# A change to a kernel

A Trainium2 kernel in raw Bass. Each change is traced through the code before it is run; then its result is given, and at the end why.

## The inputs

From the reference program:

~~~python
kernel_name = 'mk_adaln_ffn_d2_seqx_r4_fc2c5a'
~~~

The reference program's inputs, by name, type and shape:

~~~text
x: float32 [128, 64, 256]
cond_1024: float32 [128, 256]
L0_cond_W: float32 [256, 512]
L0_cond_b: float32 [256]
L0_cond_alpha: float32 [256]
L0_ffn_clip_x: float32 [1]
L0_ffn_clip_down: float32 [1]
L0_ffn_w_gate: float32 [704, 256]
L0_ffn_w_up: float32 [704, 256]
L0_ffn_w_down: float32 [256, 704]
L1_cond_w_q: float32 [256, 256]
L1_cond_b_q: float32 [256]
L1_cond_w_k: float32 [256, 256]
L1_cond_b_k: float32 [256]
L1_cond_w_v: float32 [256, 256]
L1_cond_b_v: float32 [256]
L1_cond_w_o: float32 [256, 256]
L1_cond_b_o: float32 [256]
L1_cond_w_f1: float32 [256, 1024]
L1_cond_b_f1: float32 [1024]
L1_cond_w_f2: float32 [1024, 256]
L1_cond_b_f2: float32 [256]
L1_cond_w_ada: float32 [256, 1536]
L1_cond_b_ada: float32 [1536]
L1_ffn_weight: float32 [256, 256]
L1_ffn_bias: float32 [256]
~~~

## The kernel

This version passes the check below. Parts that the changes do not touch are left out, as marked.

~~~python
import math
from contextlib import ExitStack
import numpy as np
import concourse.bass as bass
from concourse import mybir
F32 = mybir.dt.float32
BF16 = mybir.dt.bfloat16
I32 = mybir.dt.int32
I8 = mybir.dt.int8
F8 = mybir.dt.float8e4
ALU = mybir.AluOpType
ACT = mybir.ActivationFunctionType
AX = mybir.AxisListType
P = 128
B, T, D = 128, 64, 256
C = D // P
ROWS = B * T
INNER = 704
IC = -(-INNER // P)
FF = 1024
FC = FF // P
HEADS, HD = 16, 16
PAIRS = HEADS // 2
NG = 16
GR = ROWS // NG
GT = GR // P
GB = GR // T
BLK = 32
NBLK = D // BLK
EPAIRS = GB // 2
# ... lines 31 to 34 left out
MAX_TANH = float(np.float32(1.0 - 1e-5))
CLIP = math.atanh(MAX_TANH)
# ... lines 37 to 48 left out
class Chain:
    def __init__(self, eng, sem, base=0):
        self.eng, self.sem, self.base, self.n = eng, sem, base, 0
    def add(self, ins):
        ins.then_inc(self.sem, 1)
        self.n += 1
    def wait(self, back=0):
        self.eng.wait_ge(self.sem, self.base + (self.n - back))
    def do(self, ins):
        self.add(ins)
        self.wait()
# ... lines 60 to 74 left out
def recurrence(nc, dr, k):
# ... lines 76 to 80 left out
    with ctx:
# ... lines 82 to 155 left out
        def _(sp):
# ... lines 157 to 181 left out
            for n in range(T // H):
                half = n % 2
# ... lines 184 to 203 left out
                        last = nc.tensor.transpose(gsum[0][half][:, at:at + P], w0[:, oc, ic * P:(ic + 1) * P], k["ident"][:, :])
# ... lines 205 to 207 left out
                last = nc.tensor.transpose(gsum[1][0][:, cc * P:(cc + 1) * P], cond[:, cc * P:(cc + 1) * P], k["ident"][:, :])
# ... lines 209 to 223 left out
            def transpose(t):
                if t % H == 0:
                    pe.wait_ge(x_loaded[(t % U) // H], (t // U + 1) * 16)
                if t >= 2:
                    pe.wait_ge(xt_ready, t - 1)
                for c in range(C):
                    last = nc.tensor.transpose(xps[t % 2][:, c * P:(c + 1) * P], xrow[:, t % U, c * P:(c + 1) * P], k["ident"][:, :])
                last.then_inc(x_turned, 1)
# ... lines 232 to 253 left out
                        last = nc.tensor.transpose(turned[0][:, cc * D + rc * P:cc * D + (rc + 1) * P], wmq[:, rc, cc * P:(cc + 1) * P], k["ident"][:, :])
# ... lines 255 to 417 left out
                nc.vector.tensor_reduce(out=k["mask"][:, a:a + 1], in_=k["ident"][:, :].rearrange("p (g a d) -> p g a d", a=2, d=HD)[:, :, a, :],
                                        axis=AX.XY, op=ALU.add).then_inc(fold_step, 1)
# ... lines 420 to 474 left out
def hidden(nc, dr, k):
    ctx = ExitStack()
    with ctx:
# ... lines 478 to 572 left out
            nc.tensor.transpose(pg[0][:, 0:P], wide[:, :], k["ident"][:, :]).then_inc(turned, 1)
# ... lines 574 to 598 left out
            nc.tensor.transpose(pg[0][:, 0:P], wide[:, :], k["ident"][:, :]).then_inc(turned, 1)
        @block.scalar
        def _(act):
# ... lines 602 to 611 left out
            for g in range(NG):
                for j in range(IC):
# ... lines 614 to 618 left out
                    if j in BY_POOL:
                        if g >= 1:
                            act.wait_ge(pool_hid, (g - 1) * len(BY_POOL) + BY_POOL.index(j) + 1)
                        nc.scalar.activation(up[:, BY_POOL.index(j), :], pu[n % NB][:, :], ACT.Copy,
                                             scale=k["wxscale"][:, IC + j:IC + j + 1]).then_inc(up_ready, 1)
# ... lines 624 to 683 left out
def ffn(nc, dr, k):
    ctx = ExitStack()
    with ctx:
# ... lines 687 to 784 left out
        def _(pe):
# ... lines 786 to 789 left out
                    last = nc.tensor.transpose(pmt[:, D + rc * P:D + (rc + 1) * P], f1[:, f % 2, rc, :], k["ident"][:, :])
# ... lines 791 to 798 left out
            for n in range(NG):
                for half in range(2):
# ... lines 801 to 803 left out
                    for r in range(2):
                        rows = slice((2 * half + r) * P, (2 * half + r + 1) * P)
# ... lines 806 to 824 left out
                    last = nc.tensor.matmul(pmt[h * T:(h + 1) * T, v * T:(v + 1) * T], mvt[:, :, v], k["ident"][:, :].rearrange("p (m h) -> p h m", h=2)[:, h, :],
                                            start=True, stop=True)
# ... lines 827 to 857 left out
        def _(pool):
# ... lines 859 to 865 left out
            def add_x(n, half):
# ... lines 867 to 869 left out
                rows = xout[:, n % 3, 2 * half:2 * half + 2, :]
# ... lines 871 to 879 left out
        def _(dve):
# ... lines 881 to 909 left out
            for n in range(NG + 3):
                if n >= 3 and n % 2 and (n - 3) // 2 < FC:
                    add_bias((n - 3) // 2)
                if n == 4:
                    dve.wait_ge(b1_loaded, 16)
                    nc.vector.tensor_tensor_reduce(out=junkb[:, :], in0=b1c[:, :], in1=b1c[:, :], scale=1.0, scalar=0.0, op0=ALU.mult, op1=ALU.add,
                                                   accum_out=bsq[:, :]).then_inc(bsq_ready, 1)
# ... lines 917 to 937 left out
class NormScales:
# ... lines 939 to 993 left out
    def vector_norm(self, dve):
        nc, k, t = self.nc, self.k, self.v
        mean, scale, shift = k["mv"][:, self.cols, 0], k["ln"][:, self.cols, 0], k["ln"][:, self.cols, 1]
# ... lines 997 to 1030 left out
        self.first, self.parts, self.ones, self.eps2 = tiles["first"], tiles["parts"], tiles["ones"], tiles["eps2"]
        self.bmax, self.brec, self.junk, self.sc = tiles["bmax"], tiles["brec"], tiles["junk"], tiles["sc"]
        self.fT, self.fW, self.fM = tiles["fT"], tiles["fW"], tiles["fM"]
        self.S = {n: t[:, :] for n, t in self.sc.items()}
    def x1_row(self, g, j):
        return self.k["x1"][:, g * GT + j, :]
MLP_SMALL = ("un2", "lu", "ru", "su", "quad", "q2", "lq", "rq", "s1", "yn2", "ly", "ry", "sy", "sy2", "an2", "am2", "xa",
# ... lines 1038 to 1044 left out
class MlpOnPool:
# ... lines 1046 to 1048 left out
        pool, S, s = self.pool, self.z.S, self.s
# ... lines 1050 to 1054 left out
        pool, S, s = self.pool, self.z.S, self.s
# ... lines 1056 to 1058 left out
        pool.tensor_scalar(S["sy"], S["ry"], CLIP, 1.0, ALU.mult, ALU.min).then_inc(s["sy_ready"], 1)
    def scaled_norms(self, g):
        pool, S, s = self.pool, self.z.S, self.s
# ... lines 1062 to 1069 left out
        pool, S, s, sq = self.pool, self.z.S, self.s, self.k["sq"]
# ... lines 1071 to 1080 left out
    def gate_step(self, g):
        pool, S, s, sq = self.pool, self.z.S, self.s, self.k["sq"]
        ps = Small(self.nc, Chain(pool, s["pool_gate"], 8 * g))
        pool.wait_ge(s["pool_pre"], 4 * (g + 1))
        if g >= 1:
            pool.wait_ge(s["pool_top"], g)
            pool.wait_ge(s["mob_ready"], g)
        pool.wait_ge(s["act_tail"], 8 * g + 6)
        ps.tt(S["th"], S["om"], S["inv"], ALU.mult)
        ps.tt(S["den"], sq[:, g * GT:(g + 1) * GT, 0], S["th"], ALU.mult)
        ps.tt(S["den"], S["den"], S["xs"], ALU.add)
        ps.tt(S["den"], S["den"], S["th"], ALU.mult)
        ps.c.wait()
        pool.tensor_scalar(S["den"], S["den"], 1.0, EPS, ALU.add, ALU.max).then_inc(s["den_ready"], 1)
        ps.c.add(pool.tensor_tensor(S["top"], S["xs"], S["th"], ALU.add))
        ps.c.add(pool.tensor_tensor(S["k"], S["w"], S["th"], ALU.mult))
        ps.tt(S["top"], S["top"], S["th"], ALU.mult)
        ps.ts(S["top"], S["top"], 1.0, 1.0, ALU.mult, ALU.add)
        assert ps.c.n == 8
    def factors(self, g):
        pool, S, s = self.pool, self.z.S, self.s
# ... lines 1102 to 1107 left out
        pool.tensor_tensor(S["A"], S["top"], S["iden"], ALU.mult).then_inc(s["pool_top"], 1)
# ... lines 1109 to 1119 left out
        pool.tensor_tensor(self.blocks(z.q0), self.blocks(z.x2), self.spread(z.brec), ALU.mult, saturate=False).then_inc(s["v_ready"], 1)
# ... lines 1121 to 1142 left out
                last = nc.tensor.transpose(z.fT[:, c * GR + j * P:c * GR + (j + 1) * P], z.u[g % 2][:, j, c * P:(c + 1) * P], k["ident"][:, :])
# ... lines 1144 to 1169 left out
                last = nc.tensor.transpose(z.fM[:, c * GR + j * P:c * GR + (j + 1) * P], z.xd[:, j, c * P:(c + 1) * P], k["ident"][:, :])
# ... lines 1171 to 1180 left out
class MlpOnScalar:
# ... lines 1182 to 1184 left out
        nc, act, z, s, S = self.nc, self.act, self.z, self.s, self.z.S
# ... lines 1186 to 1197 left out
        nc, act, s, S = self.nc, self.act, self.s, self.z.S
# ... lines 1199 to 1204 left out
    def norms_y(self, g):
        nc, act, z, s, S = self.nc, self.act, self.z, self.s, self.z.S
        if g == 0 and self.t:
            act.wait_ge(self.t["pv_ready"], NG * EPAIRS)
        for j in range(GT):
# ... lines 1210 to 1212 left out
            nc.scalar.activation(z.junk[2], z.y2[:, j, :], ACT.Square, accum_out=z.sc["yn2"][:, j:j + 1]).then_inc(s["yn_ready"], 1)
        act.wait_ge(s["yn_ready"], (g + 1) * GT)
        if g >= 1:
            act.wait_ge(s["sy_ready"], g)
# ... lines 1217 to 1219 left out
    def norms_a(self, g):
        nc, act, z, s = self.nc, self.act, self.z, self.s
        act.wait_ge(s["a_ready"], g + 1)
        for j in range(GT):
# ... lines 1224 to 1227 left out
            nc.scalar.activation(z.junk[1], z.a[g % 2][:, j, :], ACT.Square, accum_out=z.sc["an2"][:, j:j + 1]).then_inc(s["an_ready"], 1)
    def tanh_parts(self, g):
        nc, act, z, s, S = self.nc, self.act, self.z, self.s, self.z.S
# ... lines 1231 to 1241 left out
    def inverse(self, g):
        nc, act, s, S = self.nc, self.act, self.s, self.z.S
        act.wait_ge(s["den_ready"], g + 1)
        if g >= 1:
            act.wait_ge(s["mob_ready"], g)
# ... lines 1247 to 1250 left out
    def scaled_u(self, g):
        nc, act, z, s = self.nc, self.act, self.z, self.s
        act.wait_ge(s["su_ready"], g + 1)
        for j in range(GT):
            nc.scalar.activation(z.u[g % 2][:, j, :], z.u[g % 2][:, j, :], ACT.Copy, scale=z.sc["su"][:, j:j + 1]).then_inc(s["us_ready"], 1)
    def turned_u(self, g):
        nc, act, z, s = self.nc, self.act, self.z, self.s
        act.wait_ge(s["utp_ready"], g + 1)
        if g >= 1:
            act.wait_ge(s["w_ready"], g * GT)
        elif self.t:
            act.wait_ge(self.t["qkv_ready"], NG * GT)
        for c in range(C):
            nc.scalar.activation(z.ut[:, c, :], z.fT[:, c * GR:(c + 1) * GR], ACT.Copy).then_inc(s["ut_ready"], 1)
    def scaled_a(self, g):
        nc, act, z, s = self.nc, self.act, self.z, self.s
        act.wait_ge(s["mob_ready"], g + 1)
        act.wait_ge(s["xa_ready"], (g + 1) * GT)
        for j in range(GT):
            nc.scalar.activation(z.a[g % 2][:, j, :], z.a[g % 2][:, j, :], ACT.Copy, scale=z.sc["B"][:, j:j + 1]).then_inc(s["ab_ready"], 1)
    def turned_xd(self, g):
# ... lines 1272 to 1275 left out
        elif self.t:
            act.wait_ge(self.t["score_ready"], NG * EPAIRS)
        for c in range(C):
            nc.scalar.activation(z.xdt[:, c, :], z.fM[:, c * GR:(c + 1) * GR], ACT.Copy).then_inc(s["xdt_ready"], 1)
class MlpOnVector:
# ... lines 1281 to 1298 left out
    def modulate(self, g):
        nc, dve, z, s = self.nc, self.dve, self.z, self.s
        u = z.u[g % 2]
        dve.wait_ge(s["xh_ready"], (g + 1) * GT)
        dve.wait_ge(s["sc_loaded"], (g + 1) * 32)
        nc.vector.tensor_tensor(u, u, z.scb[:, :, :], ALU.mult).then_inc(s["um_ready"], 1)
    def quads(self, g):
        nc, dve, k, z, s, S = self.nc, self.dve, self.k, self.z, self.s, self.z.S
        for j in range(GT):
# ... lines 1308 to 1312 left out
            nc.vector.tensor_tensor_reduce(out=z.junk[4], in0=z.fW[:, j, D:2 * D], in1=z.u[g % 2][:, j, :], scale=1.0, scalar=0.0,
                                           op0=ALU.mult, op1=ALU.add, accum_out=z.sc["quad"][:, j:j + 1]).then_inc(s["quad_ready"], 1)
# ... lines 1315 to 1318 left out
    def outer(self, g):
        nc, dve, k, z, s, S = self.nc, self.dve, self.k, self.z, self.s, self.z.S
        dve.wait_ge(s["act_q"], 2 * (g + 1))
        if g >= 1:
            dve.wait_ge(s["y2_ready"], g * GT)
        nc.vector.tensor_scalar(S["s1"], S["rq"], CLIP, 1.0, ALU.mult, ALU.min).then_inc(s["s1_ready"], 1)
        dve.wait_ge(s["s1_ready"], g + 1)
        if g >= 1:
            dve.wait_ge(s["a_ready"], g)
            dve.wait_ge(s["yn_ready"], g * GT)
        elif self.t:
            dve.wait_ge(self.t["qk_ready"], NG * GT)
            dve.wait_ge(self.t["ysq_ready"], NG * GT)
            dve.wait_ge(self.t["vbd_ready"], NG * 4)
        for j in range(GT):
            nc.vector.scalar_tensor_tensor(z.y2[:, j, :], z.fW[:, j, 0:D], z.sc["s1"][:, j:j + 1], k["b2"][:, :], ALU.mult, ALU.add).then_inc(s["y2_ready"], 1)
    def gated(self, g):
        nc, dve, z, s = self.nc, self.dve, self.z, self.s
        dve.wait_ge(s["y2_ready"], (g + 1) * GT)
        dve.wait_ge(s["gb_loaded"], (g + 1) * 32)
# ... lines 1339 to 1341 left out
    def gate_sums(self, g):
        nc, dve, z, s = self.nc, self.dve, self.z, self.s
        dve.wait_ge(s["a_ready"], g + 1)
        for j in range(GT):
# ... lines 1346 to 1349 left out
            nc.vector.tensor_tensor_reduce(out=z.junk[3], in0=z.a[g % 2][:, j, :], in1=z.x1_row(g, j), scale=2.0, scalar=0.0,
                                           op0=ALU.mult, op1=ALU.add, accum_out=z.sc["xa"][:, j:j + 1]).then_inc(s["xa_ready"], 1)
    def moved(self, g):
        nc, dve, z, s = self.nc, self.dve, self.z, self.s
        if g >= 1:
            dve.wait_ge(s["v_ready"], g)
        elif self.t:
            dve.wait_ge(self.t["qbd_loaded"], NG * 64)
        dve.wait_ge(s["pool_top"], g + 1)
        for j in range(GT):
            dve.wait_ge(s["ab_ready"], g * GT + j + 1)
            nc.vector.scalar_tensor_tensor(z.x2[:, j, :], z.x1_row(g, j), z.sc["A"][:, j:j + 1], z.a[g % 2][:, j, :], ALU.mult, ALU.add).then_inc(s["x2_ready"], 1)
# ... lines 1362 to 1374 left out
    def result(self, g):
        nc, dve, z, s = self.nc, self.dve, self.z, self.s
        for h in range(2):
            dve.wait_ge(s["mx_ready"], 2 * g + h + 1)
            if h == 0:
# ... lines 1380 to 1382 left out
                elif self.t:
                    dve.wait_ge(self.t["score_ready"], NG * EPAIRS)
# ... lines 1385 to 1408 left out
def attention_mlp(nc, dr, k, out):
    ctx = ExitStack()
    with ctx:
# ... lines 1412 to 1422 left out
        qk = m.sb("qk", [P, GT, 2 * D])
        qt = m.sb("qt", [P, C, GR])
        qbd = m.sb("qbd", [P, C, 4, GR])
        kpar = m.sb("kpar", [P, C, GB, 2, T])
# ... lines 1427 to 1430 left out
        ot = m.sb("ot", [P, C, GB, T])
        yo = m.sb("yo", [P, GT, D])
        a = m.sb("a", [P, GT, D])
        gb = m.sb("gb", [P, GT, D])
        xb = m.sb("xb", [P, GT, D])
        junk1 = m.sb("junk1", [P, D], BF16)
        junk2 = m.sb("junk2", [P, D], BF16)
# ... lines 1438 to 1440 left out
        NH = GT * 3 * HEADS
# ... lines 1442 to 1444 left out
        fac = m.sb("fac", [P, 3 * GT, HEADS])
        eps2 = m.sb("eps2", [P, 1])
        sc = {n: m.sb("s_" + n, [P, GT]) for n in ("un2", "lu", "ru", "su", "yn2", "ly", "ry", "sy", "sy2", "an2", "am2", "xa", "la", "rn", "n", "e", "l1", "inv", "ld", "iden",
                                                    "num", "den", "th", "k", "A", "B")}
        S = {n: t[:, :] for n, t in sc.items()}
        fA = m.ps("fA", [P, 1024])
        fB = m.ps("fB", [P, 1024])
        bank = m.ps("bk", [P, GT, 512])
# ... lines 1453 to 1460 stand in the diff
        for tag in ("_x", "_a", "_b"):
            s.update({n + tag: m.sem(n + tag) for n in NORM_SIGNALS})
        N = ROWS // P
        def rows4(flat, at):
            return flat[:, at:at + GT * D].rearrange("p (j d) -> p j d", d=D)
        flat_o = o[:, :, :].rearrange("p e d -> p (e d)")
        rden = o[:, :, :].rearrange("p (n e) d -> p n (e d)", e=2)
        flat_ot = ot[:, :, :, :].rearrange("p c e t -> p (c e t)")
# ... lines 1469 to 1471 left out
        flat_qk = qk[:, :, :].rearrange("p j w -> p (j w)")
# ... lines 1473 to 1477 left out
        flat_kpar = kpar[:, :, :, :, :].rearrange("p c e a t -> p (c e a t)")
        flat_vbd = vbd[:, :, :, :, :].rearrange("p j h q w -> p (j h q w)")
        z = MlpTiles(k, u=(u[:, :, :], xf[:, :, :]), a=(rows4(flat_y, GT * D), rows4(flat_y, 2 * GT * D)), scb=scb[:, :, :], shb=shb[:, :, :],
# ... lines 1481 to 1486 left out
                     sc={n: m.sb("z_" + n, [P, GT]) for n in MLP_SMALL}, fT=fA, fW=bank, fM=fB)
# ... lines 1488 to 1494 left out
        def once(stage, g):
            if 0 <= g < NG and (stage.__func__, g) not in issued:
                issued.add((stage.__func__, g))
                stage(g)
# ... lines 1499 to 1506 left out
        def by_batch(x):
            return x.rearrange("p (b t) -> p b t", t=T)
        @block.sync
        def _(sp):
# ... lines 1511 to 1543 left out
            for i in range(NG + 1):
                head, front, mid, tail = stages(i)
# ... lines 1546 to 1552 left out
                if i == NG:
                    sp.wait_ge(s["hs_ready"], NG * GT)
# ... lines 1555 to 1559 left out
                if front:
                    sp.wait_ge(s["qts_ready"], (i + 1) * C)
# ... lines 1562 to 1566 left out
                if mid:
                    if i >= 2:
                        sp.wait_ge(s["x1_ready"], (i - 1) * GT)
                    sp.dma_start(xb[:, :, :], row_group(k["x_dram"], i - 1)).then_inc(s["xb_loaded"], 16)
            sp.wait_ge(s["score_ready"], NG * EPAIRS)
# ... lines 1572 to 1583 left out
        def _(pool):
            clear(pool, k["spent"])
            start = Chain(pool, s["pool_start"])
            for t, v in ((eps2[:, :], EPS * EPS), (ones[:, :], 1.0)):
# ... lines 1588 to 1593 left out
            pool.memset(sc["e"][:, 0:1], 0.0).then_inc(s["const_ready"], 1)
# ... lines 1595 to 1602 left out
                pool.wait_ge(s["um_ready"], g + 1)
                pool.wait_ge(s["sh_loaded"], (g + 1) * 32)
                pool.tensor_tensor(u[:, :, :], u[:, :, :], shb[:, :, :], ALU.add).then_inc(s["u_ready"], 1)
            def clip_u(g):
                pool.wait_ge(s["act_u"], 2 * (g + 1))
# ... lines 1608 to 1613 stand in the diff
                ps.tt(S["sy2"], S["sy"], S["sy"], ALU.mult)
                pool.wait_ge(s["an_ready"], (g + 1) * GT)
                if g >= 1:
                    pool.wait_ge(s["act_tail"], 8 * g - 2)
                ps.tt(S["am2"], S["sy2"], S["an2"], ALU.mult, s["am_ready"])
            def gate_step(i):
                g = i - 2
                ps = Small(nc, Chain(pool, s["pool_tail"], g * 13 + 1))
                pool.wait_ge(s["act_tail"], 8 * g + 6)
                pool.wait_ge(s["xa_ready"], (g + 1) * GT)
                ps.ts(S["num"], S["e"], -1.0, 1.0, ALU.mult, ALU.add)
                ps.tt(S["th"], S["num"], S["inv"], ALU.mult)
                ps.tt(S["k"], S["th"], S["rn"], ALU.mult)
                ps.tt(S["th"], S["th"], S["th"], ALU.mult)
                ps.tt(S["k"], S["k"], S["sy"], ALU.mult)
                ps.tt(S["num"], S["k"], S["xa"], ALU.mult)
                ps.ts(S["num"], S["num"], 2.0, 1.0, ALU.mult, ALU.add)
                ps.tt(S["den"], k["sq"][:, g * GT:(g + 1) * GT, 0], S["th"], ALU.mult)
                ps.tt(S["den"], S["den"], S["num"], ALU.add)
                ps.c.wait()
                pool.tensor_scalar(S["den"], S["den"], EPS, 0.0, ALU.max, ALU.add).then_inc(s["den_ready"], 1)
                ps.tt(S["num"], S["num"], S["th"], ALU.add)
                ps.tt(S["k"], S["k"], k["sq"][:, g * GT:(g + 1) * GT, 1], ALU.mult)
                ps.c.wait()
                pool.wait_ge(s["act_tail"], 8 * g + 8)
                ps.tt(S["A"], S["num"], S["iden"], ALU.mult)
                ps.tt(S["B"], S["k"], S["iden"], ALU.mult, s["mob_ready"])
                assert ps.c.n == 12
# ... lines 1642 to 1644 left out
            start.do(pool.memset(headsum[0:T, 0:HD], 1.0))
            pool.memset(headsum[T:2 * T, HD:2 * HD], 1.0).then_inc(s["zero_ready"], 1)
            pool.wait_ge(s["zero_ready"], 1)
            clip_u(0)
            for i in range(NG + 1):
                head, front, mid, tail = stages(i)
# ... lines 1651 to 1682 stand in the diff
                once(second.scaled_norms, i - 2)
                once(second.products, i - 4)
                once(second.clip_u, i)
                once(second.prepared, i - 2)
                once(second.gate_step, i - 2)
                once(second.quotients, i - 3)
                once(second.factors, i - 2)
                if i == 1:
                    scaled_norms(NG - 1)
                    gate_step(NG + 1)
                once(second.clip_y, i - 1)
        @block.tensor
        def _(pe):
            second = MlpOnTensor(nc, pe, k, z, zs, s)
            def turn_x(g):
                pe.wait_ge(s["u_ready"], g + 1)
                if g >= 1:
                    pe.wait_ge(s["y_ready"], g * GT - 1)
                for c in range(C):
                    for j in range(GT):
                        last = nc.tensor.transpose(fA[:, c * GR + j * P:c * GR + (j + 1) * P], u[:, j, c * P:(c + 1) * P], k["ident"][:, :])
                last.then_inc(s["xt_ready"], 1)
            def turn(i):
                head, front, mid, tail = stages(i)
# ... lines 1707 to 1713 stand in the diff
                        for c in range(C):
                            for r in range(2):
                                rows, at = slice(r * T, (r + 1) * T), (e % 2 * C + c) * 2 * T
                                last = nc.tensor.matmul(bk[r][:, at:at + 2 * T], kpar[rows, c, e, :, :].rearrange("p a t -> p (a t)"),
                                                        qbd[rows, c, 2 * r:2 * r + 2, e * T:(e + 1) * T], start=True, stop=True)
                    last.then_inc(s["score_ready"], 1)
                def values(n):
                    if n == 0:
                        pe.wait_ge(s["vbd_ready"], i * 4)
                    if n >= 2:
                        pe.wait_ge(s["o_ready"], (i - 1) * EPAIRS + n - 1)
                    pe.wait_ge(s["exp_ready"], (i - 1) * EPAIRS + n + 1)
                    for h in range(2):
                        for c in range(C):
                            for q in range(4):
                                x = h * C + c
                                nc.tensor.matmul(bk[2 + n % 2][VW * q:VW * (q + 1), x * T:(x + 1) * T], vbd[:, n, h, 4 * c + q, :],
                                                 pt_pairs[n % 2][:, q // 2, x, q % 2, :], start=True, stop=True)
                    for q in range(4):
                        last = nc.tensor.matmul(bk[2 + n % 2][VW * q:VW * (q + 1), VALS:2 * VALS], headsum[:, :],
                                                pt_pairs[n % 2][:, q // 2, :, q % 2, :], start=True, stop=True)
                    last.then_inc(s["pv_ready"], 1)
                def products(j):
                    if j == 0:
                        pe.wait_ge(s["ut_ready"], (i + 1) * C)
                    if j == 1 and i >= 2:
                        pe.wait_ge(s["yo_ready"], (i - 1) * C)
                    if j >= 2:
                        pe.wait_ge(s["y_ready"], i * GT + (j - 1))
                    dst = (fA, fB)[j % 2]
# ... lines 1744 to 1748 left out
                if front:
                    products(0)
                if mid:
                    scores(0)
                if front:
                    products(1)
                if mid:
                    values(0)
                if front:
                    products(2)
                if mid:
# ... lines 1760 to 1804 stand in the diff
                turn(i)
            for i in range(NG + 5):
                once(second.mixed, i - 5)
                once(second.wide, i - 1)
                once(second.turn_xd, i - 4)
                once(second.turn_u, i)
        @block.scalar
        def _(act):
# ... lines 1813 to 1818 left out
            def squares_u(g):
                act.wait_ge(s["u_ready"], g + 1)
                for j in range(GT):
                    if g >= 1 or j:
                        act.wait_ge(s["un_ready"], g * GT + j)
                    nc.scalar.activation(junk1[:, :], u[:, j, :], ACT.Square, accum_out=sc["un2"][:, j:j + 1]).then_inc(s["un_ready"], 1)
            def turned_u(g):
                act.wait_ge(s["xt_ready"], g + 1)
                if g >= 1:
                    act.wait_ge(s["qkv_ready"], g * GT)
                for c in range(C):
                    nc.scalar.activation(ut[:, c, :], fA[:, c * GR:(c + 1) * GR], ACT.Copy).then_inc(s["ut_ready"], 1)
            def norms_u(g):
                act.wait_ge(s["un_ready"], (g + 1) * GT)
                if g >= 1:
                    act.wait_ge(s["su_ready"], g)
                c = Chain(act, s["act_u"], 2 * g)
                c.do(nc.scalar.activation(S["lu"], S["un2"], ACT.Ln, bias=eps2[:, 0:1]))
# ... lines 1837 to 1842 stand in the diff
                        act.wait_ge(s["hs_ready"], i * GT + (j - 1))
                    nc.scalar.activation(ysq[:, j % 2, :], y[:, j, :], ACT.Square).then_inc(s["ysq_ready"], 1)
                def exponentials(n):
                    act.wait_ge(s["score_ready"], (i - 1) * EPAIRS + (n + 1))
                    if n >= 2:
                        act.wait_ge(s["pv_ready"], (i - 1) * EPAIRS + (n - 1))
                    nc.scalar.activation(pt[n % 2], bank[:, 0:2, :].rearrange("p r n -> p (r n)"), ACT.Exp, scale=1.0 / math.sqrt(HD)).then_inc(s["exp_ready"], 1)
                def inverse_sums(n):
                    act.wait_ge(s["pv_ready"], (i - 1) * EPAIRS + (n + 1))
                    nc.scalar.activation(rden[:, n, :], bk[2 + n % 2][:, VALS:2 * VALS], ACT.Ln).then_inc(s["dln_ready"], 1)
                    act.wait_ge(s["dln_ready"], (i - 1) * EPAIRS + (n + 1))
                    nc.scalar.activation(rden[:, n, :], rden[:, n, :], ACT.Exp, scale=-1.0).then_inc(s["rden_ready"], 1)
                g = i - 2
                c = Chain(act, s["act_tail"], 8 * g)
                def norms_a():
                    for j in range(GT):
# ... lines 1859 to 1864 left out
                        nc.scalar.activation(junk3[:, :], a[:, j, :], ACT.Square, accum_out=sc["an2"][:, j:j + 1]).then_inc(s["an_ready"], 1)
                def tanh_parts():
                    act.wait_ge(s["am_ready"], g + 1)
                    if g >= 1:
                        act.wait_ge(s["mob_ready"], g)
                    c.do(nc.scalar.activation(S["la"], S["am2"], ACT.Ln, bias=eps2[:, 0:1]))
                    c.add(nc.scalar.activation(S["rn"], S["la"], ACT.Exp, scale=-0.5))
                    c.do(nc.scalar.activation(S["n"], S["la"], ACT.Exp, scale=0.5))
                    c.do(nc.scalar.activation(S["e"], S["n"], ACT.Exp, scale=-2.0))
                    c.do(nc.scalar.activation(S["l1"], S["e"], ACT.Ln, bias=ones[:, 0:1]))
                    c.add(nc.scalar.activation(S["inv"], S["l1"], ACT.Exp, scale=-1.0))
                def inverse():
                    act.wait_ge(s["den_ready"], g + 1)
                    c.do(nc.scalar.activation(S["ld"], S["den"], ACT.Ln))
                    c.add(nc.scalar.activation(S["iden"], S["ld"], ACT.Exp, scale=-1.0))
                def scaled_a():
                    act.wait_ge(s["mob_ready"], g + 1)
                    for j in range(GT):
                        nc.scalar.activation(x1_row(g, j), a[:, j, :], ACT.Copy, scale=sc["B"][:, j:j + 1]).then_inc(s["ab_ready"], 1)
                if i == NG + 1:
# ... lines 1885 to 1912 stand in the diff
                if front:
                    act.wait_ge(s["tot_ready"], i + 1)
                    nc.scalar.activation(rnh[:, :], hsum[:, :], ACT.Ln, bias=eps2[:, 0:1]).then_inc(s["lnh_ready"], 1)
                    act.wait_ge(s["lnh_ready"], i + 1)
                    nc.scalar.activation(rnh[:, :], rnh[:, :], ACT.Exp, scale=-0.5).then_inc(s["rn_ready"], 1)
                if i == NG:
                    once(second.scaled_u, 0)
                if mid:
                    exponentials(3)
# ... lines 1922 to 1937 stand in the diff
                    for c_ in range(C):
                        act.wait_ge(s["qkt_ready"], i * (2 * C) + (c_ + 1))
# ... lines 1940 to 1947 stand in the diff
                                                 scale=k["mask"][:, par:par + 1]).then_inc(s["kpar_ready"], 1)
# ... lines 1949 to 1967 stand in the diff
            for i in range(NG + 1):
                turn(i)
            last_gate = turn(NG + 1)
            for i in range(NG + 5):
# ... lines 1972 to 1984 left out
                once(second.turned_u, i - 1)
# ... lines 1986 to 1995 left out
        def _(dve):
# ... lines 1997 to 2002 left out
            def modulate(g):
                dve.wait_ge(s["xhat_ready"], (g + 1) * GT)
                dve.wait_ge(s["sc_loaded"], (g + 1) * 32)
                nc.vector.tensor_tensor(u[:, :, :], u[:, :, :], scb[:, :, :], ALU.mult).then_inc(s["um_ready"], 1)
            def turn(i):
                head, front, mid, tail = stages(i)
                def gated():
                    dve.wait_ge(s["yo_ready"], (i - 1) * C)
                    dve.wait_ge(s["gb_loaded"], (i - 1) * 32)
                    dve.wait_ge(s["xb_loaded"], (i - 1) * 16)
                    if i >= 3:
                        dve.wait_ge(s["ab_ready"], (i - 2) * GT)
                    nc.vector.tensor_tensor(a[:, :, :], yo[:, :, :], gb[:, :, :], ALU.mult).then_inc(s["a_ready"], 1)
                    dve.wait_ge(s["a_ready"], i - 1)
                    for j in range(GT):
                        if i >= 3 or j:
                            dve.wait_ge(s["xa_ready"], (i - 2) * GT + j)
                        nc.vector.tensor_tensor_reduce(out=junk4[:, :], in0=a[:, j, :], in1=xb[:, j, :], scale=1.0, scalar=0.0,
                                                       op0=ALU.mult, op1=ALU.add, accum_out=sc["xa"][:, j:j + 1]).then_inc(s["xa_ready"], 1)
                def product(j):
                    dst = (fA, fB)[j % 2]
                    if j == 0:
                        dve.wait_ge(s["su_ready"], i + 1)
                        if mid:
                            dve.wait_ge(s["vbd_ready"], i * 4)
                    dve.wait_ge(s["qkv_ready"], i * GT + (j + 1))
                    nc.vector.scalar_tensor_tensor(y[:, j, :], dst[:, 0:QKV], sc["su"][:, j:j + 1], k["bqkv"][:, :], ALU.mult, ALU.add).then_inc(s["y_ready"], 1)
                def head_norms(j):
                    dve.wait_ge(s["ysq_ready"], i * GT + (j + 1))
                    nc.vector.tensor_reduce(out=hsum[:, j * 3 * HEADS:(j + 1) * 3 * HEADS], in_=ysq[:, j % 2, :].rearrange("p (h d) -> p h d", d=HD),
                                            axis=AX.X, op=ALU.add).then_inc(s["hs_ready"], 1)
                def outputs(n):
                    dve.wait_ge(s["rden_ready"], (i - 1) * EPAIRS + (n + 1))
                    nc.vector.tensor_tensor(ot[:, :, 2 * n:2 * n + 2, :].rearrange("p c e t -> p e c t"),
                                            bk[2 + n % 2][:, 0:VALS].rearrange("p (e c t) -> p e c t", c=C, t=T),
                                            rden[:, n, :].rearrange("p (e c t) -> p e c t", c=C, t=T), ALU.mult).then_inc(s["o_ready"], 1)
                def moved():
                    for j in range(GT):
                        dve.wait_ge(s["ab_ready"], (i - 2) * GT + (j + 1))
                        nc.vector.scalar_tensor_tensor(x1_row(i - 2, j), xb[:, j, :], sc["A"][:, j:j + 1], x1_row(i - 2, j), ALU.mult, ALU.add).then_inc(s["x1_ready"], 1)
                def moments():
                    for j in range(GT):
                        dve.wait_ge(s["x1_ready"], (i - 2) * GT + (j + 1))
# ... lines 2046 to 2051 left out
                if i == NG + 1:
                    return {"gated": gated, "moved": moved, "moments": moments}
                if front:
                    product(0)
                if tail:
                    gated()
                if i == NG:
                    once(second.norm, 0)
                    once(second.modulate, 0)
# ... lines 2061 to 2066 stand in the diff
                if i == NG - 1:
                    scales_a.vector_squares(dve)
# ... lines 2069 to 2076 stand in the diff
                    head_norms(3)
                    dve.wait_ge(s["hs_ready"], (i + 1) * GT)
                    nc.vector.tensor_reduce(out=hsum[:, NH:], in_=hsum[:, 0:NH].rearrange("p (v h) -> p v h", h=HEADS), axis=AX.X, op=ALU.add).then_inc(s["tot_ready"], 1)
                if mid:
                    outputs(1)
                if i == NG - 1:
                    scales_a.vector_quotient(dve)
                if front:
                    dve.wait_ge(s["rn_ready"], i + 1)
                    nc.vector.tensor_scalar(sb[:, :], rnh[:, NH:], CLIP * TO_HEADS, TO_HEADS, ALU.mult, ALU.min).then_inc(s["sb_ready"], 1)
# ... lines 2087 to 2095 stand in the diff
                    once(second.norm, 1)
                    once(second.modulate, 1)
# ... lines 2098 to 2103 stand in the diff
                                dve.wait_ge(s["fac_ready"], i + 1)
                                if i == 0:
                                    dve.wait_ge(s["zero_ready"], 1)
                                if mid:
                                    dve.wait_ge(s["pv_ready"], i * EPAIRS)
                            nc.vector.tensor_tensor(vbd[w, :, h, :, a_ * HD:(a_ + 1) * HD],
# ... lines 2110 to 2115 stand in the diff
                        if i >= 2 and c == 0:
                            dve.wait_ge(s["a_ready"], i - 1)
                            dve.wait_ge(s["yn_ready"], (i - 1) * GT)
                        nc.vector.scalar_tensor_tensor(yo[:, 2 * c:2 * c + 2, :], fB[:, c * 512:(c + 1) * 512].rearrange("p (j d) -> p j d", j=2), FROM_HEADS,
                                                       k["bo"][:, :].unsqueeze(1).broadcast_to([P, 2, D]), ALU.mult, ALU.add).then_inc(s["yo_ready"], 1)
                if tail:
# ... lines 2122 to 2128 left out
            modulate(0)
# ... lines 2130 to 2160 left out
def build(nc, dr, out):
    ctx = ExitStack()
    with ctx:
        def keep(name, shape, dt=F32):
            return ctx.enter_context(nc.sbuf_tensor("k_" + name, shape, dt))
        N = ROWS // P
# ... lines 2167 to 2181 left out
        with ExitStack() as layer0:
# ... lines 2183 to 2193 left out
            with nc.sbuf_tensor("k_hs", [P, NG, C, GR], F32) as hs:
                k["hs"] = hs
                recurrence(nc, dr, k)
                with nc.sbuf_tensor("k_own", [P, 5, IC, GR], F32) as own:
# ... lines 2198 to 2200 left out
        with nc.sbuf_tensor("k_x1", [P, N, D], F32) as x1:
# ... lines 2202 to 2222 left out
~~~

## The check

Each version is built for the chip and then run in the instruction-level simulator with its race detector on. The run must end, and the outputs must be finite and agree with the reference within bounds. A version can fail by a data race, a semaphore race, a deadlock, NaN or inf, wrong values, a read of memory that it has not written, or a refusal by the build. The simulator fills memory that was never written with NaN and refuses most reads of bytes that still belong to an earlier tile. The race detector takes semaphore waits and drains, with what follows from them, as order. Queue order serves between TensorE's matmuls and transposes, except in the row-tile case below; on another engine it does not order a compute instruction's write after an earlier compute instruction's read, whatever the distance. It also counts as data races, when nothing orders them, two engines on one PSUM bank and 32-partition quadrant, reads included; two matmuls from different row tiles of one tiling mode into one bank and quadrant; and two Pool instructions in which different Q7 cores both read or both write the same 16 partitions, the cores being counted from each operand's start partition. A wait on an engine's compute instruction covers its earlier compute instructions. Most reads of SBUF or PSUM bytes last written under another tensor's name are refused, padding included.

## Change 1, to the kernel above

~~~diff
--- before.py
+++ after.py
@@ -1453,8 +1453,8 @@
         bk = [bank[:, i, :] for i in range(GT)]
         names = ("xf_loaded", "xb_loaded", "gb_loaded", "sc_loaded", "sh_loaded", "qbd_loaded", "pool_start", "const_ready", "pool_tail", "act_tail", "act_u", "act_y",
                  "xhat_ready", "um_ready", "u_ready", "xt_ready", "ut_ready", "un_ready", "su_ready", "qkv_ready",
-                 "y_ready", "ysq_ready", "hs_ready", "tot_ready", "lnh_ready", "rn_ready", "sb_ready", "fac_ready", "qk_ready",
-                 "vbd_ready", "qkt_ready", "qts_ready", "kpar_ready", "xs_ready", "score_ready", "exp_ready", "pv_ready", "rden_ready",
+                 "y_ready", "ysq_ready", "hs_ready", "tot_ready", "lnh_ready", "rn_ready", "sb_ready", "fac_ready", "qk_ready", "qk_dve", "kpar_dve",
+                 "vbd_ready", "qkt_ready", "qts_ready", "kpar_ready", "score_ready", "exp_ready", "pv_ready", "rden_ready",
                  "o_ready", "dln_ready", "yop_ready", "yo_ready", "yn_ready", "sy_ready", "a_ready", "an_ready", "am_ready",
                  "xa_ready", "den_ready", "mob_ready", "ab_ready", "x1_ready", "bst_ready", "mv_ready", "zero_ready")
         s = {n: m.sem(n) for n in names}
@@ -1608,6 +1608,11 @@
                 if g >= 1:
                     pool.wait_ge(s["y_ready"], g * GT)
                 pool.tensor_scalar(S["su"], S["ru"], CLIP, 1.0, ALU.mult, ALU.min).then_inc(s["su_ready"], 1)
+            def scaled_y(i):
+                pool.wait_ge(s["act_y"], 2 * i)
+                if i >= 2:
+                    pool.wait_ge(s["mob_ready"], i - 1)
+                pool.tensor_scalar(S["sy"], S["ry"], CLIP, 1.0, ALU.mult, ALU.min).then_inc(s["sy_ready"], 1)
             def scaled_norms(g):
                 ps = Small(nc, Chain(pool, s["pool_tail"], g * 13))
                 pool.wait_ge(s["sy_ready"], g + 1)
@@ -1651,32 +1656,26 @@
                 if head:
                     norm(i + 1)
                 if tail:
+                    scaled_y(i - 1)
                     scaled_norms(i - 2)
-                    gate_step(i)
                 if head:
                     shift(i + 1)
+                if tail:
+                    gate_step(i)
                 if front:
                     pool.wait_ge(s["fac_ready"], i + 1)
                     if i >= 1:
                         pool.wait_ge(s["qkt_ready"], i * 2 * C)
-                    for j in range(GT):
+                    for j in range(GT // 2):
                         pool.tensor_tensor(qk[:, j, :].rearrange("p (h d) -> p h d", d=HD), y[:, j, 0:2 * D].rearrange("p (h d) -> p h d", d=HD),
                                            fac[:, 3 * j:3 * j + 2, :].rearrange("p q h -> p (q h)").unsqueeze(2).broadcast_to([P, 2 * HEADS, HD]),
                                            ALU.mult).then_inc(s["qk_ready"], 1)
                 if i == NG:
                     once(second.clip_u, 0)
-                if tail:
-                    pool.wait_ge(s["ab_ready"], (i - 1) * GT)
-                    pool.wait_ge(s["xs_ready"], (i - 1) * GT)
-                    rows = k["x1"][:, (i - 2) * GT:(i - 1) * GT, :]
-                    pool.tensor_tensor(rows, rows, xb[:, :, :], ALU.add).then_inc(s["x1_ready"], GT)
                 if head:
                     clip_u(i + 1)
-                if mid:
-                    pool.wait_ge(s["act_y"], 2 * i)
-                    if i >= 2:
-                        pool.wait_ge(s["mob_ready"], i - 1)
-                    pool.tensor_scalar(S["sy"], S["ry"], CLIP, 1.0, ALU.mult, ALU.min).then_inc(s["sy_ready"], 1)
+                if i == NG:
+                    scaled_y(i)
                 if i == NG:
                     once(second.clip_u, 1)
             for i in range(NG + 4):
@@ -1707,7 +1706,8 @@
                 def scores(n):
                     if n == 0:
                         pe.wait_ge(s["qbd_loaded"], i * (4 * 16))
-                        pe.wait_ge(s["kpar_ready"], i * (2 * C))
+                        pe.wait_ge(s["kpar_ready"], i * C)
+                        pe.wait_ge(s["kpar_dve"], i * C)
                     else:
                         pe.wait_ge(s["exp_ready"], (i - 1) * EPAIRS + n)
                     for e in (2 * n, 2 * n + 1):
@@ -1760,45 +1760,50 @@
                     scores(1)
                 if front:
                     products(3)
+                def turn_qk(half):
+                    for j in range(GT):
+                        if half == 0 and j < GT // 2:
+                            pe.wait_ge(s["qk_ready"], i * (GT // 2) + j + 1)
+                        elif half == 0:
+                            pe.wait_ge(s["qk_dve"], i * (GT // 2) + j - GT // 2 + 1)
+                        for b in (2 * half, 2 * half + 1):
+                            last = nc.tensor.transpose(bk[b][:, j * P:(j + 1) * P], qk[:, j, b * P:(b + 1) * P], k["ident"][:, :])
+                            if j == GT - 1:
+                                last.then_inc(s["qkt_ready"], 1)
+                def out_product(j):
+                    if front and j == 0:
+                        pe.wait_ge(s["y_ready"], (i + 1) * GT)
+                    pe.wait_ge(s["o_ready"], (i - 1) * EPAIRS + j + 1)
+                    for c in range(C):
+                        last = nc.tensor.matmul(fB[:, j * D:(j + 1) * D], ot[:, c, 2 * j:2 * j + 2, :].rearrange("p e t -> p (e t)"), k["wo"][:, c, :],
+                                                start=(c == 0), stop=(c == C - 1))
+                    if j % 2:
+                        last.then_inc(s["yop_ready"], 1)
                 if mid:
-                    for n in range(2, EPAIRS):
-                        scores(n)
-                        values(n - 1)
+                    scores(2)
+                    values(1)
+                    scores(3)
                 if i == NG:
                     once(second.turn_u, 0)
                 if head:
                     turn_x(i + 1)
                 if mid:
-                    values(EPAIRS - 1)
-                def turn_qk(half):
-                    for j in range(GT):
-                        if half == 0:
-                            pe.wait_ge(s["qk_ready"], i * GT + j + 1)
-                        for b in (2 * half, 2 * half + 1):
-                            last = nc.tensor.transpose(bk[b][:, j * P:(j + 1) * P], qk[:, j, b * P:(b + 1) * P], k["ident"][:, :])
-                            if j == GT - 1:
-                                last.then_inc(s["qkt_ready"], 1)
-                def out_products(half):
-                    if front and half == 0:
-                        pe.wait_ge(s["y_ready"], (i + 1) * GT)
-                    for j in (2 * half, 2 * half + 1):
-                        pe.wait_ge(s["o_ready"], (i - 1) * EPAIRS + j + 1)
-                        for c in range(C):
-                            last = nc.tensor.matmul(fB[:, j * D:(j + 1) * D], ot[:, c, 2 * j:2 * j + 2, :].rearrange("p e t -> p (e t)"), k["wo"][:, c, :],
-                                                    start=(c == 0), stop=(c == C - 1))
-                    last.then_inc(s["yop_ready"], 1)
+                    values(2)
+                    out_product(0)
+                    out_product(1)
+                    values(3)
                 if front:
                     if mid:
                         pe.wait_ge(s["exp_ready"], i * EPAIRS)
                     turn_qk(0)
                 if mid:
-                    out_products(0)
+                    out_product(2)
                 if front:
                     if mid:
                         pe.wait_ge(s["o_ready"], i * EPAIRS)
                     turn_qk(1)
                 if mid:
-                    out_products(1)
+                    out_product(3)
             pe.wait_ge(s["const_ready"], 1)
             turn_x(0)
             for i in range(NG + 1):
@@ -1837,6 +1842,18 @@
                 c.add(nc.scalar.activation(S["ru"], S["lu"], ACT.Exp, scale=-0.5))
             def turn(i):
                 head, front, mid, tail = stages(i)
+                def squares_yo(i):
+                    for j in range(GT):
+                        act.wait_ge(s["yo_ready"], (i - 1) * C + (j // 2 + 1))
+                        if i >= 2 or j:
+                            act.wait_ge(s["yn_ready"], (i - 1) * GT + j)
+                        nc.scalar.activation(junk2[:, :], yo[:, j, :], ACT.Square, accum_out=sc["yn2"][:, j:j + 1]).then_inc(s["yn_ready"], 1)
+                    cy = Chain(act, s["act_y"], 2 * (i - 1))
+                    act.wait_ge(s["yn_ready"], i * GT)
+                    if i >= 2:
+                        act.wait_ge(s["sy_ready"], i - 1)
+                    cy.do(nc.scalar.activation(S["ly"], S["yn2"], ACT.Ln, bias=eps2[:, 0:1]))
+                    cy.add(nc.scalar.activation(S["ry"], S["ly"], ACT.Exp, scale=-0.5))
                 def square_y(j):
                     act.wait_ge(s["y_ready"], i * GT + (j + 1))
                     if i >= 1 or j >= 2:
@@ -1885,28 +1902,31 @@
                     return {"norms_a": norms_a, "tanh_parts": tanh_parts, "inverse": inverse, "scaled_a": scaled_a}
                 if mid:
                     exponentials(0)
+                if i >= 2:
+                    squares_yo(i - 1)
                 if front:
                     square_y(0)
-                if tail and i <= NG:
+                if tail:
                     norms_a()
                 if front:
                     square_y(1)
                 if mid:
                     inverse_sums(0)
-                if tail and i <= NG:
+                if tail:
                     tanh_parts()
                 if mid:
                     exponentials(1)
                 if front:
                     square_y(2)
+                if mid:
+                    exponentials(2)
+                if front:
+                    square_y(3)
                 if i == NG - 1:
                     scales_a.scalar_norms(act)
-                if tail and i <= NG:
+                if tail:
                     inverse()
-                if front:
-                    square_y(3)
                 if mid:
-                    exponentials(2)
                     inverse_sums(1)
                 if i == NG:
                     once(second.norms_u, 0)
@@ -1922,16 +1942,10 @@
                     inverse_sums(2)
                 if i == NG - 1:
                     scales_a.scalar_log(act)
-                if tail and i <= NG:
+                if tail:
                     scaled_a()
-                    for j in range(GT):
-                        nc.scalar.activation(xb[:, j, :], xb[:, j, :], ACT.Copy, scale=sc["A"][:, j:j + 1]).then_inc(s["xs_ready"], 1)
-                if head:
-                    turned_u(i + 1)
-                if i == NG:
-                    once(second.turned_u, 0)
                 if mid:
-                    inverse_sums(EPAIRS - 1)
+                    inverse_sums(3)
                 if i == NG - 1:
                     scales_a.scalar_root(act)
                 if front:
@@ -1940,8 +1954,12 @@
                         if i >= 1 and c_ == 0:
                             act.wait_ge(s["qbd_loaded"], i * (4 * 16))
                         nc.scalar.activation(qt[:, c_, :], bk[c_][:, :], ACT.Copy).then_inc(s["qts_ready"], 1)
-                if front:
-                    for c_ in range(C):
+                if head:
+                    turned_u(i + 1)
+                if i == NG:
+                    once(second.turned_u, 0)
+                if front:
+                    for c_ in range(1):
                         act.wait_ge(s["qkt_ready"], i * (2 * C) + (C + c_ + 1))
                         for par in range(2):
                             nc.scalar.activation(kpar[:, c_, :, par, :], by_batch(bk[C + c_][:, :]), ACT.Copy,
@@ -1949,19 +1967,8 @@
                 if head:
                     squares_u(i + 1)
                     norms_u(i + 1)
-                if mid:
-                    for j in range(GT):
-                        act.wait_ge(s["yo_ready"], (i - 1) * C + (j // 2 + 1))
-                        if i >= 2 or j:
-                            act.wait_ge(s["yn_ready"], (i - 1) * GT + j)
-                        nc.scalar.activation(junk2[:, :], yo[:, j, :], ACT.Square, accum_out=sc["yn2"][:, j:j + 1]).then_inc(s["yn_ready"], 1)
-                if mid:
-                    cy = Chain(act, s["act_y"], 2 * (i - 1))
-                    act.wait_ge(s["yn_ready"], i * GT)
-                    if i >= 2:
-                        act.wait_ge(s["sy_ready"], i - 1)
-                    cy.do(nc.scalar.activation(S["ly"], S["yn2"], ACT.Ln, bias=eps2[:, 0:1]))
-                    cy.add(nc.scalar.activation(S["ry"], S["ly"], ACT.Exp, scale=-0.5))
+                if i == NG:
+                    squares_yo(i)
             turned_u(0)
             squares_u(0)
             norms_u(0)
@@ -2061,6 +2068,9 @@
                     once(second.shift, 0)
                 if front:
                     product(1)
+                if head:
+                    modulate(i + 1)
+                if front:
                     head_norms(0)
                 if mid:
                     outputs(0)
@@ -2069,8 +2079,6 @@
                 if front:
                     product(2)
                     head_norms(1)
-                if head:
-                    modulate(i + 1)
                 if front:
                     product(3)
                     head_norms(2)
@@ -2087,9 +2095,20 @@
                     dve.wait_ge(s["sb_ready"], i + 1)
                     nc.vector.scalar_tensor_tensor(fac[:, :, :], rnh[:, 0:NH].rearrange("p (v h) -> p v h", h=HEADS), CLIP,
                                                    sb[:, :].unsqueeze(2).broadcast_to([P, 3 * GT, HEADS]), ALU.mult, ALU.min).then_inc(s["fac_ready"], 1)
+                if front:
+                    dve.wait_ge(s["fac_ready"], i + 1)
+                    if i >= 1:
+                        dve.wait_ge(s["qkt_ready"], i * 2 * C)
+                    for j in range(GT // 2, GT):
+                        nc.vector.tensor_tensor(qk[:, j, :].rearrange("p (h d) -> p h d", d=HD), y[:, j, 0:2 * D].rearrange("p (h d) -> p h d", d=HD),
+                                                fac[:, 3 * j:3 * j + 2, :].rearrange("p q h -> p (q h)").unsqueeze(2).broadcast_to([P, 2 * HEADS, HD]),
+                                                ALU.mult).then_inc(s["qk_dve"], 1)
                 if mid:
                     outputs(2)
+                if not front and mid:
                     outputs(3)
+                if tail:
+                    moved()
                 if i == NG - 1:
                     scales_a.vector_scale(dve)
                 if i == NG:
@@ -2098,6 +2117,8 @@
                     once(second.shift, 1)
                 if front:
                     for a_ in range(2):
+                        if a_ == 1 and mid:
+                            outputs(3)
                         for h in range(2):
                             r, w = slice(h * T, (h + 1) * T), slice(a_ * T, (a_ + 1) * T)
                             if a_ == 0 and h == 0:
@@ -2110,6 +2131,11 @@
                                                     y[r, :, 2 * D:].rearrange("p j (q a d) -> p j q a d", a=2, d=HD)[:, :, :, a_, :],
                                                     fac[r, :, :].rearrange("p (j v) (q a) -> p j v q a", v=3, a=2)[:, :, 2, :, a_].unsqueeze(3).broadcast_to([T, GT, PAIRS, HD]),
                                                     ALU.mult).then_inc(s["vbd_ready"], 1)
+                if front:
+                    for c in (1,):
+                        dve.wait_ge(s["qkt_ready"], i * (2 * C) + (C + c + 1))
+                        for par in range(2):
+                            nc.vector.tensor_scalar(kpar[:, c, :, par, :], by_batch(bk[C + c][:, :]), k["mask"][:, par:par + 1], None, ALU.mult).then_inc(s["kpar_dve"], 1)
                 if mid:
                     for c in range(C):
                         dve.wait_ge(s["yop_ready"], (i - 1) * C + (c + 1))
~~~

### Trace

1. The diff, hunk by hunk.
 - Names: adds `qk_dve` and `kpar_dve`, drops `xs_ready`.
 - Pool helper `scaled_y(i)`: writes `sy` from `ry`, increments `sy_ready`.
 - Pool turn: `scaled_y(i-1)` in the tail, `gate_step` after `shift`, `qk` loop cut from `GT` to `GT // 2`, the x1 add removed, and at i == NG also `scaled_y(i)`.
 - PE `scores`: waits `kpar_ready` and `kpar_dve`, each at i*C.
 - PE turn: `turn_qk` waits on two semaphores, and `out_product(j)` is interleaved with `values`.
 - ACT: `squares_yo` replaces the block at the turn's end, `exponentials(2)` and `square_y(3)` come earlier, the xb scaling is removed, `turned_u` is later, and kpar is done for c = 0 only.
 - DVE: `modulate` earlier, `qk` for j = 2, 3, `moved()` in each tail, `outputs(3)` inside the vbd loop, and kpar for c = 1 from bk[3].

2. Constants: ROWS = 128*64 = 8192, NG = 16, GR = 512, GT = 4, GB = 8, EPAIRS = 4, C = 2.

3. x1 path. Could `moved()` read a stale A or xb? It waits `ab_ready` at (i-2)*4+j+1. ACT raises that after `act.wait_ge(s["mob_ready"], g + 1)`, which follows Pool's writes of A and B. xb was waited for in `gated()` through `xb_loaded` (i-1)*16. SP reloads xb after `x1_ready` (i-1)*GT. DVE now adds 4 single increments per tail where Pool added GT at once, so at i = 2 the count is 4, as SP waits. The removed `xs_ready` has no printed reader left. The order holds.

4. `sy` path. At i = 2, ACT runs `squares_yo(1)`, which needs `yo_ready` 1 and 2 from DVE turn 1. `act_y` reaches 2, Pool's `scaled_y(1)` waits for 2, and `sy_ready` becomes 1, which `scaled_norms(0)` wants. At i = 3, `squares_yo(2)` waits `sy_ready` 1, which protects `ly` and `ry`; `scaled_y(2)` waits `mob_ready` 1, which protects `sy`. At i = 16 both `scaled_y(15)` and `scaled_y(16)` run, with `mob_ready` 15 given by `gate_step(16)`. The yo rewrite waits `yn_ready` (i-1)*GT, produced early in ACT turn i. These counts agree.

5. Does a middle turn, i = 5, lock up?
 - DVE: product(0), gated, product(1), `modulate(6)` needing Pool's norm(6), which heads Pool's turn.
 - ACT: exp0, squares, norms_a, then tanh needing `am_ready` from `scaled_norms`, which precedes `shift`. The printed waits of `shift` are met by `modulate(6)`. `inverse` needs `den_ready`, from `gate_step` after that shift.
 - PE: scores(2) needs exp1, scores(3) needs exp2, turn_x(6) needs the shift. values(2) needs outputs(0), out_product(1) needs outputs(1), values(3) needs outputs(1) and exp3.
 - DVE outputs(3) needs inverse_sums(3), which follows scaled_a. The vbd start needs values(3), and turn_qk(1) needs outputs(3).
 No cycle appears among the printed lines. The hidden waits of Pool's norm are not judged.

6. `qk` halves. In turn i Pool gives `qk_ready` 2i+1 and 2i+2, DVE gives `qk_dve` 2i+1 and 2i+2, and `turn_qk(0)` waits exactly those. Both writers first wait `qkt_ready` i*4, so PE has finished reading the old qk. Is the DVE read of y safe from the next product? `dve.wait_ge(s["vbd_ready"], i * 4)` comes at product(0), and the vbd writes follow the qk ones on DVE. Pool's reads of y come before `su_ready` of the next group. Ordered.

7. kpar. ACT gives 2 per turn and DVE gives 2 per turn, so `scores(0)` of turn i waits 2i on each. DVE reads bk[3] after `qkt_ready` 4i+4 while ACT reads bk[2], which is another bank. The Trainium skill's PSUM page says engines collide only on the same bank and quadrant. The next values(1) into bk[3] follows the `kpar_dve` wait on PE. The tensor_scalar takes a [P,1] mask with PSUM in and SBUF out, which VectorE may do.

8. fB. out_product 0 and 1 fill its first bank and 2 and 3 its second. `yop_ready` rises at j = 1 and 3, so DVE reads a bank that PE has left. At i = NG the `y_ready` wait is absent, but `o_ready` from outputs(0) of that turn follows the preceding yo evacuation on DVE. It is covered.

9. Who else waits on the semaphores whose totals changed? `qk_ready` formerly rose 4 per front turn, 64 over turns 0 to 15. Now Pool's `for j in range(GT // 2)` raises it 2 per turn, 32 in all; DVE's other 32 go to `qk_dve`. `MlpOnVector.outer` is untouched: `dve.wait_ge(self.t["qk_ready"], NG * GT)`, meaning 64, on the branch for g = 0 when `self.t` is set.

10. Is that branch taken? `t` supplies names such as `qk_ready`, `vbd_ready` and `ysq_ready`, which are keys of this function's `s`. The PE object is printed as `MlpOnTensor(nc, pe, k, z, zs, s)`. DVE's constructor is left out, but `once(second.norm, 0)` shows the same arrangement. The old total was exactly 64, so the old wait was met with no spare. No line of the change touches it or adds to `qk_ready`.

11. Consequence: in the second stage DVE reaches `outer(0)` with `qk_ready` at 32 and stops. `y2_ready` never rises, ACT's norms_y and DVE's gated work for group 0 cannot follow, and the remaining groups stall. Other changed totals: `kpar_ready` falls from 64 to 32, with no printed end-of-stage reader. `x1_ready` keeps its total of 4 per group.

12. Weighing. The attention turns look ordered: the riskiest new accesses, DVE's bk[3] read and `moved()` on xb, close on `kpar_dve` and `x1_ready`. The wait for 64 against a ceiling of 32 fails on every schedule. The forecast is a hang on the Vector engine at the start of the second MLP's `outer(0)`.

Verdict before the run: it deadlocks (chance of passing: 4 in 100).

### Result

The version deadlocked.

~~~text
DeadlockException: Deadlock detected!
simulate(): machine quiescent with 44 timeline(s) still parked — deadlock:
  core 0 I-11316: parked on SemWait { wait: SyncWait { sync_type: semaphore, id: 102, ant_name: Some("t_z_y2_ready"), wait_mode: sem_ge_imm, wait_value: Some(1), wait_reg: None }, receive_overhead_ns: 29 }
  core 0 I-13994: parked on SemWait { wait: SyncWait { sync_type: semaphore, id: 102, ant_name: Some("t_z_y2_ready"), wait_mode: sem_ge_imm, wait_value: Some(1), wait_reg: None }, receive_overhead_ns: 8 }
[cut]
~~~

## Trying a fix

Steps 9 to 11 found it: `outer(0)` wants `qk_ready` at 64, Pool now gives 32, so no `y2_ready` increment follows; both printed lines park on `t_z_y2_ready` for 1. The message is cut. The repair asks for Pool's 32; the `vbd_ready` wait for 64 covers DVE's share.

~~~diff
--- before.py
+++ after.py
@@ -1328,5 +1328,5 @@
             dve.wait_ge(s["yn_ready"], g * GT)
         elif self.t:
-            dve.wait_ge(self.t["qk_ready"], NG * GT)
+            dve.wait_ge(self.t["qk_ready"], NG * (GT // 2))
             dve.wait_ge(self.t["ysq_ready"], NG * GT)
             dve.wait_ge(self.t["vbd_ready"], NG * 4)
~~~

Pool's two increments in each of 16 front turns reach 32, so the wait is met and still stands behind every Pool read of `y`. DVE's own `qk` instructions precede its vbd ones, and the `vbd_ready` wait asks for all 64 of those, so they are ordered without a `qk_dve` wait. The remaining risk is a left-out reader of `qk_ready` or `kpar_ready` with an old total, or a race that the hang hid. Chance of passing: 84 in 100.

The patched version passed the check.

The pass confirms the count of 32 and shows no second fault in the simulator; the patched version was not run on a chip. The patch cures the fault: Pool's last `qk` instruction is still awaited, and DVE's half is ordered by the `vbd_ready` wait. It adds no wait and gives up no part of the change. The new DVE `kpar` and `qk` work and `moved()` were tested only together, so none is proven alone.

## Why change 1 failed

The deciding rule is the code's own arithmetic: a wait for at least a count never passes when every increment in the program adds up to less. Before the change Pool gave four increments per front turn, which met the wait exactly and put all reads of `y` by the `qk` instructions before the second stage's first `y2` writes. That `y2` lies on bytes of `y` is inferred from the waits in `outer`, since the line that places it is left out. A chip would hang as well: the Trainium skill's page on debugging hangs names unsatisfiable semaphore waits as a cause. Not run.

The trace in hindsight. The forecast was right, and steps 9 to 11 decided it. Step 5 has one slip, without effect on the forecast: `modulate(6)` meets only the wait of `shift` on `um_ready`, not its other printed wait, on `sh_loaded`. Step 10 rested on DVE's left-out constructor for `self.t` being set; the patched version, which edits that branch alone and passes, settles the doubt. Step 5 left the hidden waits of Pool's norm unjudged; the patched version keeps the whole reordered turn, so in the simulator no cycle lies there. The same pass settles the accesses of steps 6 to 8 for the simulator only. The trace named no second fault.

To carry over. When a change alters how often a semaphore is raised, as when part of a loop moves to another engine with its own semaphore, recount the semaphore's final total and compare it with every wait on it, including waits in later stages that reach it through another name such as `self.t["qk_ready"]`.
